# A change to a kernel

A Trainium2 kernel in raw Bass. Each change is traced through the code before it is run; then its result is given, and at the end why.

## The inputs

From the reference program:

~~~python
kernel_name = 'mk_early_fusion_d1_tok_img768_r4_623f56'
~~~

The reference program's inputs, by name, type and shape:

~~~text
x: float32 [32, 3, 112, 112]
txt: float32 [32, 32, 192]
L0_tok_pl_w: float32 [192, 3, 16, 16]
L0_tok_pl_b: float32 [192]
L0_tok_pl_dw: float32 [192, 1, 3, 3]
L0_tok_pl_pw: float32 [192, 192, 1, 1]
L0_tok_pl_pwb: float32 [192]
L0_tok_pg_w1: float32 [192, 768, 1, 1]
L0_tok_pg_b1: float32 [192]
L0_tok_pg_dw: float32 [192, 1, 3, 3]
L0_tok_pg_pw: float32 [192, 192, 1, 1]
L0_tok_pg_pwb: float32 [192]
L0_tok_pg_w2: float32 [192, 192, 1, 1]
L0_tok_pg_b2: float32 [192]
L0_tok_alpha: float32 [1, 192, 1, 1]
L0_tok_f1_dw: float32 [192, 1, 3, 3]
L0_tok_f1_pw: float32 [192, 192, 1, 1]
L0_tok_f1_pwb: float32 [192]
L0_tok_f2_dw: float32 [192, 1, 3, 3]
L0_tok_f2_pw: float32 [192, 192, 1, 1]
L0_tok_f2_pwb: float32 [192]
L0_tok_f3_dw: float32 [192, 1, 3, 3]
L0_tok_f3_pw: float32 [192, 192, 1, 1]
L0_tok_f3_pwb: float32 [192]
L0_tok_ln_g: float32 [192]
L0_tok_ln_b: float32 [192]
L0_tok_cls: float32 [1, 1, 192]
L0_attn_w_norm1: float32 [192]
L0_attn_W_in: float32 [384, 192]
L0_attn_W_gate: float32 [384, 192]
L0_attn_W_xproj: float32 [128, 384]
L0_attn_W_dt: float32 [384, 96]
L0_attn_b_dt: float32 [384]
L0_attn_A_log: float32 [384, 16]
L0_attn_D_skip: float32 [384]
L0_attn_W_out: float32 [192, 384]
L0_attn_w_ffn_norm: float32 [192]
L0_attn_W_up: float32 [512, 192]
L0_attn_W_gate_ffn: float32 [512, 192]
L0_attn_W_down: float32 [192, 512]
L0_ffn_ln1_g: float32 [192]
L0_ffn_ln1_b: float32 [192]
L0_ffn_in_proj_w: float32 [576, 192]
L0_ffn_in_proj_b: float32 [576]
L0_ffn_out_proj_w: float32 [192, 192]
L0_ffn_out_proj_b: float32 [192]
L0_ffn_ln2_g: float32 [192]
L0_ffn_ln2_b: float32 [192]
L0_ffn_router_w: float32 [8, 192]
L0_ffn_router_b: float32 [8]
L0_ffn_w1: float32 [8, 192, 768]
L0_ffn_b1: float32 [8, 768]
L0_ffn_w2: float32 [8, 768, 192]
L0_ffn_b2: float32 [8, 192]
~~~

## The kernel

This version passes the check below. Parts that the changes do not touch are left out, as marked.

~~~python
import itertools
from contextlib import ExitStack
import numpy as np
import concourse.bass as bass
from concourse import mybir
F32 = mybir.dt.float32
BF16 = mybir.dt.bfloat16
I32 = mybir.dt.int32
ALU = mybir.AluOpType
ACT = mybir.ActivationFunctionType
AX = mybir.AxisListType
B = 32
D = 192
HD = D // 2
# ... lines 15 to 17 left out
S = 1 + PATCHES + TXT
# ... lines 19 to 22 left out
class Own:
    def __init__(self, eng, sem, base=0):
        self.eng, self.sem, self.base, self.n = eng, sem, base, 0
# ... lines 26 to 29 left out
    def need(self, n):
        self.eng.wait_ge(self.sem, self.base + n)
class Stage:
    pass
def stack(base, *tensors):
    at = {}
    for name, size in tensors:
        at[name] = base
        base += -(-size // 32) * 32
    return at, base
# ... lines 40 to 63 left out
V_N = 129
CH = 4
IM = B // CH
NP = IM * PATCHES
# ... lines 68 to 78 left out
def tokenizer(nc, ctx, at, ps, H, vec, ident, eye, xcol, w_pl, w_pg, had, pw_mix, w96, vecs, pwb_row, lng_row, lnb_row, cls_row, txt):
    if True:
        def sb(name, shape, dt=F32):
            return nc.alloc_sbuf_tensor_at(name, shape, dt, offset=at[name])
        sems = []
        def sem(name):
            sems.append(ctx.enter_context(nc.semaphore(name)))
            return sems[-1]
# ... lines 87 to 98 left out
        L2 = sb("L2", [HD, 2, CH, NP])
# ... lines 100 to 104 left out
        TWO, PAIRS = ROW * GRID + PATCHES, IM // 2
        T0 = P1[0:TWO].rearrange("p k n -> p (k n)")[:, 0:CH * PAIRS * D].rearrange("p (b c) -> p b c", b=CH * PAIRS)
        rows = sb("rows", [TWO, 3, D])
# ... lines 108 to 144 left out
        def dw(eng, own, src, dst, tiles, c, col, done, given=None, read=None, tap=tap, parts=TAP_PARTS):
            part = src.shape[0]
            for k in tiles:
                if given is not None:
                    eng.wait_ge(*given(k))
                for t in range(9):
                    if t == 8 and read is not None:
                        eng.wait_ge(*read(k))
                    w = vec[0:part, col + 9 * k + t:col + 9 * k + t + 1]
                    for a, b in parts:
                        cols = slice(a * GRID, b * GRID)
                        acc = flat(psF[0:part, cols])
# ... lines 157 to 160 left out
                        else:
                            i = eng.scalar_tensor_tensor(flat(dst[:, k, cols]) if t == 8 else acc, tap(src, k, c, t, a, b), w, acc,
# ... lines 163 to 165 left out
            eng.sem_inc(done, 1)
# ... lines 167 to 195 left out
        def tensor(pe, tail):
# ... lines 197 to 233 left out
            for w in range(WAVES):
# ... lines 235 to 279 left out
                if w == WAVES - 2:
                    pe.wait_ge(s_r1, CH)
                    tail("first gates")
# ... lines 283 to 298 left out
        def scalar(act, tail):
# ... lines 300 to 303 left out
            for k, row in enumerate((pwb_row, lng_row, lnb_row)):
                act.dma_start(rows[:, k, :], row.rearrange("(a c) -> a c", a=1).broadcast_to([TWO, D])).then_inc(s_rows, 16)
# ... lines 306 to 347 left out
            for w in range(WAVES):
# ... lines 349 to 363 left out
                if w < CH:
# ... lines 365 to 368 left out
                    for k in range(2):
                        act.activation(L2[:, k, w, :], psA[0:HD, k, 0:NP], ACT.Identity,
# ... lines 371 to 403 left out
                if w == WAVES - 2:
                    tail("first gates")
                if w == CH - 2:
                    diagonals()
        def vector(v, tail):
# ... lines 409 to 416 left out
            def take_rows(c):
                for n in range(c * FILLS, (c + 1) * FILLS):
                    v.wait_ge(s_f[2], n + 1)
                    v.tensor_tensor(T0[:, 2 * n:2 * n + 2, :], f3_bank[n % 2].rearrange("p (j c) -> p j c", j=2),
                                    rows[:, 0:1, :].broadcast_to([TWO, 2, D]), ALU.add).then_inc(s_t0, 1)
# ... lines 422 to 428 left out
                for b in range(c * PAIRS, (c + 1) * PAIRS):
                    i = own.did(v.scalar_tensor_tensor(T0[:, b, :], T0[:, b, :], mv[:, b, 0:1], rows[:, 1, :], ALU.subtract, ALU.mult))
                own.need(i)
            def norm_rows(c):
                v.wait_ge(s_rs, c + 1)
                for b in range(c * PAIRS, (c + 1) * PAIRS):
                    i = v.scalar_tensor_tensor(T0[:, b, :], T0[:, b, :], rs[:, b:b + 1], rows[:, 2, :], ALU.mult, ALU.add)
# ... lines 436 to 473 left out
            tail("last rows")
            norm_rows(CH - 1)
        def gpsimd(g, tail):
            own = Own(g, s_ownp)
            def roots(c):
                g.wait_ge(s_mv, (c + 1) * PAIRS)
                a = slice(c * PAIRS, (c + 1) * PAIRS)
# ... lines 481 to 498 left out
            for w in range(WAVES):
# ... lines 500 to 514 left out
                if 0 <= w - 2 < CH:
                    c = w - 2
                    g.wait_ge(s_r2, c + 1)
                    for k in range(2):
                        i = g.tensor_tensor(by_images(PF[2], k, c), L2[:, k, c, :].rearrange("p (r i c) -> p r i c", i=IM, r=GRID),
# ... lines 520 to 528 left out
G = 4
N = G * S
ROUNDS = B // G
INNER = 384
NI = INNER // 128
STATE = 16
FFN = 512
NF = FFN // 128
EXPERTS = 8
TILES = B * S * 2 // 128 + EXPERTS - 1
RW = 208
CAP = -(-B * S // 128) * 128
BUCKET_ROWS = EXPERTS * CAP + 8 * 128
def at_least(eng, sem, value):
    if not isinstance(value, int) or value > 0:
        eng.wait_ge(sem, value)
HEADS = 12
DH = 16
DFF = 768
KF = DFF // 128
# ... lines 549 to 551 left out
def attention_front(nc, ctx, at, ps, H, vec, ident, w_qk, w_v, w_ao, w_r, rows_c, cst):
    def sb(name, shape, dt=F32):
        return nc.alloc_sbuf_tensor_at(name, shape, dt, offset=at[name])
    def sem(name):
        return ctx.enter_context(nc.semaphore(name))
# ... lines 557 to 560 left out
    kB = sb("kB", [128, 2, 3, G, 4, S]); V = sb("V", [S, 2, G, HEADS, DH + 1]); XS = sb("XS", [S, 2, G, RW]); inc = sb("c_inc", [S, EXPERTS, G + 1])
# ... lines 562 to 568 left out
    def loads(sp):
        for dst, src in ((wqk, w_qk), (wv, w_v), (wao, w_ao), (wr, w_r), (cs, cst)):
            sp.dma_start(dst[:], src).then_inc(s_w, 16)
        sp.dma_start(bro[:], rows_c.rearrange("(a n) -> a n", a=1).broadcast_to([S, 2 * D + EXPERTS])).then_inc(s_w, 16)
# ... lines 573 to 604 left out
    def project(pe, name, m_, done):
        for k in range(2):
            mm = pe.matmul(ps[:, BANKS[name], 0:N], wqk[:, k, m_, :], x2T[:, k, :], start=k == 0, stop=k == 1)
        mm.then_inc(done, 1)
# ... lines 609 to 628 left out
    def keep_keys(act, j, par, m_, place):
        act.wait_ge(s_k, j * 3 + (m_ + 1))
        for h in range(4):
            c = slice(32 * h, 32 * h + 32)
# ... lines 633 to 652 left out
def mamba(nc, ctx, block, at, ps, tok, fr, H, vec, ident, w_zg, w_x, w_dt, a_log, w_o, w_ug, w_dn, bc_d, xs):
    if True:
        def sb(name, shape, dt=F32):
            return nc.alloc_sbuf_tensor_at(name, shape, dt, offset=at[name])
        def sem(name):
            return ctx.enter_context(nc.semaphore(name))
        mv = sb("b_mv", [S, B, 2]); root = sb("b_root", [S, 2, B]); nb = sb("b_nb", [S, 2, B]); negm = sb("b_negm", [S, B])
        st = sb("b_st", [S, IM, 6]); r1, r12, nb1, nb12 = root[:, 0, :], root[:, 1, :], nb[:, 0, :], nb[:, 1, :]
        wzg = sb("wzg", [128, 3, INNER]); wx = sb("wx", [128, NI, 128]); wdt = sb("wdt", [HD, INNER])
        wo = sb("wo", [128, NI, D]); wug = sb("wug", [128, 3, FFN]); wdn = sb("wdn", [128, NF, D])
        A = sb("A", [128, NI, STATE])
        zero = sb("b_zero", [128, RW])
        s_w = sem("b_w"); s_wA = sem("b_wA"); s_wo = sem("b_wo"); s_wug = sem("b_wug"); s_cst = sem("b_cst"); s_zero = sem("b_zs"); s_zf = sem("b_zf")
# ... lines 666 to 671 stand in the diff
        sg = sb("sg", [128, 2, N]); z = sb("z", [128, 2, NI * N]); dtin = sb("dtin", [HD, N])
# ... lines 673 to 679 stand in the diff
        ss = sb("b_ss", [S, G]); ms = sb("b_ms", [S, G]); rr = sb("b_rr", [S, G])
        SIDE, SIDE0, BANK_A, BANK_S, BANK_Y = 2, 6, 0, 2, 4
        HALF = NI * N // 2
        s_A = sem("b_A"); s_A2 = sem("b_A2"); s_r1 = sem("b_r1s")
        s_hn = sem("b_hn"); s_tr = sem("b_tr"); s_hT = sem("b_hT"); s_gt = sem("b_gt"); s_zi = sem("b_zi")
        s_sg = sem("b_sg"); s_z = sem("b_z"); s_xp = sem("b_xp"); s_dtin = sem("b_dtin")
# ... lines 686 to 692 stand in the diff
        hs = ps[:, BANK_S:BANK_S + 2, :].rearrange("p a b -> p (a b)")[:, 0:NI * N]
        PIECES = ((0, 0, 0, N), (0, 1, N, HALF), (1, 1, HALF, 2 * N), (1, 2, 2 * N, 3 * N))
        def f2(t):
            return t.rearrange("p a b -> p (a b)")
        SIDE_TILES = [("O0", 0, s_x1, 2, 1), ("O1", 0, s_x1, 2, 2), ("RT0", 1, s_hT, 2, 1), ("RT1", 1, s_hT, 2, 2),
                      ("RG0", 1, s_z, 3, 1), ("RI0", 1, s_z, 3, 1), ("RG1", 1, s_z, 3, 2), ("RI1", 1, s_z, 3, 2),
                      ("RG2", 1, s_z, 3, 3), ("RI2", 1, s_z, 3, 3), ("X", 1, s_dtin, 1, 1),
                      ("PT0", 0, s_hfT, 2, 1), ("PT1", 0, s_hfT, 2, 2), ("D0", 1, s_xd, 3, 1), ("D1", 1, s_xd, 3, 2),
                      ("D2", 1, s_xd, 3, 3), ("G0", 0, s_av, 4, 1), ("U0", 0, s_av, 4, 1),
                      ("G1", 0, s_av, 4, 2), ("U1", 0, s_av, 4, 2), ("G2", 0, s_av, 4, 3), ("U2", 0, s_av, 4, 3),
# ... lines 703 to 707 left out
        WIDE.update(N0=BANK_Y, N1=BANK_Y + 1)
# ... lines 709 to 712 left out
        def program(engine, scan_first, step, pre, post, ending, side_first=False, done=(), late=lambda: None):
# ... lines 714 to 722 left out
            for s in range(STATE):
                if s not in done:
# ... lines 725 to 728 left out
            late()
# ... lines 730 to 735 left out
                turn(last, 1, s, True, True, False)
            ending(last)
        @block.sync
        def _(sp):
            def tail(point):
                if point == "stages over":
                    for dst, src in ((wzg, w_zg), (wx, w_x), (wdt, w_dt)):
                        sp.dma_start(dst[:], src).then_inc(s_w, 16)
                if point == "last sums":
# ... lines 745 to 750 stand in the diff
                sp.wait_ge(s_BCs, j + 1)
                if j >= 2:
                    sp.wait_ge(s_bx, (j - 1) * STATE)
# ... lines 754 to 763 stand in the diff
                    sp.wait_ge(s_zero, 1)
# ... lines 765 to 777 stand in the diff
            def free(name, mine, other):
                n = PLACE[name]
                side = SIDE_TILES[n][1]
                for back in range(1, len(SIDE_TILES) // SIDE + 1):
                    k = n - SIDE * back
                    _, kind, s_free, per, at = SIDE_TILES[k]
                    index = mine if kind == side else other
                    if index is None:
                        continue
                    if k < 0:
# ... lines 788 to 791 left out
            def turn(src, names, done, mine, other):
                for k in range(2):
# ... lines 794 to 796 left out
                    mm.then_inc(done, 1)
            def pair(banks, w, x, m, done):
                c_ = slice(m * 128, (m + 1) * 128)
                for k in range(2):
                    pe.matmul(ps[:, banks[k], 0:N], w[:, k, c_], x[:, 0, :], start=True, stop=False)
                for k in range(2):
                    half = slice(64 * k, 64 * k + 64)
                    pe.matmul(ps[:, banks[k], 0:N], w[half, 2, c_], x[half, 1, :], start=False, stop=True).then_inc(done[k], 1)
            def step_size(name, m, j, other):
                free(name, j, other)
                pe.matmul(ps[:, bank(name), 0:N], wdt[:, m * 128:(m + 1) * 128], dtin[:], start=True, stop=True).then_inc(s_dtp, 1)
            def pre(j, par, s, other):
                if s == 2:
                    pe.wait_ge(s_hn, j + 1)
                    turn(hn, ("RT0", "RT1"), s_tr, j, other)
                if s in (3, 4, 5):
# ... lines 813 to 817 left out
                    pair((bank(f"RG{m}"), bank(f"RI{m}")), wzg, hT, m, (s_gt, s_zi))
                if s == 6:
                    pe.wait_ge(s_z, j * 3 + 3)
                    free("X", j, other)
                    for k in range(NI):
                        mm = pe.matmul(ps[:, bank("X"), 0:N], wx[:, k, :], z[:, par, k * N:(k + 1) * N],
                                       start=k == 0, stop=k == NI - 1)
# ... lines 825 to 831 left out
            def post(p, par, s, other):
                if s == 1:
                    pe.wait_ge(s_xl, (p + 1) * G)
                    for h in range(2):
                        free(f"O{h}", p, other)
                        pe.matmul(ps[0:S, bank(f"O{h}"), 0:2 * D], ident[0:S, 0:S], xl[:, par, 2 * h:2 * h + 2, :], start=True, stop=False)
                        if h == 0:
                            pe.wait_ge(s_y, p + 1)
                        for q in range(2):
                            c = (2 * h + q) * S
                            for k in range(NI):
                                mm = pe.matmul(ps[0:S, bank(f"O{h}"), q * D:(q + 1) * D], y[:, k * N + c:k * N + c + S], wo[:, k, :],
                                               start=False, stop=q == 1 and k == NI - 1)
# ... lines 845 to 864 left out
                            free(f"N{h}", p, other)
                        pe.matmul(ps[0:S, wide(f"N{h}", p), 0:2 * D], ident[0:S, 0:S], x1[:, 2 * h:2 * h + 2, :], start=True, stop=False)
                        for q in range(2):
                            c = (2 * h + q) * S
                            for k in range(NF):
                                mm = pe.matmul(ps[0:S, wide(f"N{h}", p), q * D:(q + 1) * D], av[:, k, c:c + S], wdn[:, k, :],
                                               start=False, stop=q == 1 and k == NF - 1)
                        mm.then_inc(s_dn, 1)
            def first():
                pe.wait_ge(tok.s_t0, CH * IM // 4)
                pe.sem_inc(s_left, 1)
                pe.wait_ge(s_cst, 2)
            def add_y(i, par, s):
                pe.wait_ge(s_hc, i * STATE + (s + 1))
                if s == 0:
                    at_least(pe, s_y, i)
                if s == STATE - 1:
                    if isinstance(i, int) and i == 0:
                        pe.wait_ge(s_skip, 1)
                    for h, m, a, b in PIECES:
                        pe.matmul(ps[:, BANK_Y + h, a - h * HALF:b - h * HALF], skip[:, m, :], z[:, par, a:b], start=False, stop=False)
                for h in range(2):
                    mm = pe.matmul(ps[:, BANK_Y + h, 0:HALF], ident[:], f2(hc[:, s % LONG])[:, h * HALF:(h + 1) * HALF],
                                   start=s == 0, stop=s == STATE - 1)
                mm.then_inc(s_ys, 1)
            def step(i, par, s, last):
                add_y(i, par, s)
            def late():
                pe.wait_ge(s_wo, 32)
                pe.wait_ge(s_wug, 16)
            EARLY = (2, 3, 4)
            def tail(point):
                for s in {"first gates": (2, 3), "second gates": (4,)}[point]:
                    pre(0, 0, s, None)
# ... lines 899 to 921 left out
            program(pe, first, step, pre, post, ending, side_first=True, done=EARLY, late=late)
        @block.scalar
        def _(act):
            def keep_turned(dst, names, v_, done, kept, j):
                high = slice(64, 128)
                act.wait_ge(done, j * 2 + 1)
                act.activation(dst[:, 0, :], ps[:, bank(names[0]), 0:N], ACT.Identity, bias=0.0, scale=vec[:, v_:v_ + 1]).then_inc(kept, 1)
                act.wait_ge(done, j * 2 + 2)
                for rows in (high, slice(0, 64)):
                    a = act.activation(dst[rows, 1, :], ps[high, bank(names[1]), 0:N], ACT.Identity, bias=0.0, scale=vec[high, v_ + 1:v_ + 2])
# ... lines 932 to 935 left out
            def softplus_in(j, m):
                act.wait_ge(s_dtp, j * 3 + (m + 1))
                act.activation(rl[:, m, :], ps[:, bank(f"D{m}"), 0:N], ACT.Relu, bias=vec[:, V_B_DT + m:V_B_DT + m + 1])
                act.activation(ax[:, m, :], ps[:, bank(f"D{m}"), 0:N], ACT.Abs, bias=vec[:, V_B_DT + m:V_B_DT + m + 1]).then_inc(s_xd, 1)
            def logarithm(j):
                act.wait_ge(s_u, j + 1)
                act.activation(f2(lnw[:]), f2(u[:]), ACT.Ln, bias=1.0).then_inc(s_c1, 1)
            def pre(j, par, s, other):
                if s == 1:
                    if isinstance(j, int) and j == 0:
                        act.wait_ge(s_r1, 1)
                    for q in range(G):
                        h_, b = rows_of(j, q)
                        a = act.activation(hn[:, q, :], h_, ACT.Identity, bias=nb12[:, b], scale=r12[:, b])
                    a.then_inc(s_hn, 1)
                if s == 2:
                    keep_turned(hT, ("RT0", "RT1"), V_H_NORM, s_tr, s_hT, j)
                if s in (3, 4, 5):
# ... lines 954 to 957 left out
                    act.activation(sg[:, m % 2, :], ps[:, bank(f"RG{m}"), 0:N], ACT.Tanh, scale=0.5).then_inc(s_sg, 1)
                if s == 6:
                    act.wait_ge(s_xp, j + 1)
                    at_least(act, s_bd, j * 16)
                    act.activation(BCs[:], ps[96:96 + 2 * STATE, bank("X"), 0:N], ACT.Copy).then_inc(s_BCs, 1)
                    act.activation(dtin[:], ps[0:HD, bank("X"), 0:N], ACT.Copy).then_inc(s_dtin, 1)
# ... lines 964 to 966 left out
                if s == 9:
                    softplus_in(j, 2)
                    act.wait_ge(s_xd, j * 3 + 3)
                    act.activation(f2(u[:]), f2(ax[:]), ACT.Exp, scale=-1.0).then_inc(s_u, 1)
# ... lines 971 to 1008 left out
            def decays(i, par, t):
                for h, parts in ((0, ((0, 0, G, 0), (1, 0, G // 2, N))), (1, ((1, G // 2, G, 0), (2, 0, G, N // 2)))):
                    at_least(act, s_scan, 2 * (i * STATE + t) + (h - 1))
# ... lines 1012 to 1018 left out
                    a.then_inc(s_ab, 1)
            def first():
# ... lines 1021 to 1029 left out
            def drain(p):
                act.wait_ge(s_ys, p * STATE + STATE)
                act.activation(y[:].rearrange("p (a n) -> p a n", a=2), ps[:, BANK_Y:BANK_Y + 2, 0:HALF], ACT.Copy).then_inc(s_y, 1)
            def step(i, par, s, last):
# ... lines 1034 to 1037 left out
                if s == 3 and isinstance(i, int) and i == 0:
                    act.wait_ge(s_bx, 1)
                    for m in range(NI):
                        a = act.activation(skip[:, m, :], ident[:], ACT.Copy, scale=vec[:, V_DSKIP + m:V_DSKIP + m + 1])
                    a.then_inc(s_skip, 1)
            def late():
                act.wait_ge(s_r1, CH)
            def tail(point):
                for s in {"first gates": (1, 2, 3), "second gates": (4,)}[point]:
# ... lines 1047 to 1068 left out
            program(act, first, step, pre, post, ending, side_first=True, done=(1, 2, 3, 4), late=late)
        @block.vector
        def _(v):
# ... lines 1072 to 1074 left out
            def chunk_stats(c):
                a = slice(c * IM, (c + 1) * IM)
# ... lines 1077 to 1088 left out
            def pre(j, par, s, other):
                if s in (3, 4, 5):
# ... lines 1091 to 1093 left out
                    v.scalar_tensor_tensor(z[:, par, m * N:(m + 1) * N], sg[:, m % 2, :], 1.0, ps[:, bank(f"RI{m}"), 0:N],
                                           ALU.add, ALU.mult).then_inc(s_z, 1)
                if s == 10 and isinstance(j, int) and j == 0:
                    v.wait_ge(s_u, 1)
                    v.tensor_scalar(f2(ax[:]), f2(u[:]), 1.0, -1.0, ALU.add, ALU.add).then_inc(s_w1, 1)
                    v.wait_ge(s_w1, 1)
                    v.tensor_tensor(f2(ax[:]), f2(u[:]), f2(ax[:]), ALU.subtract).then_inc(s_sp, 1)
                    v.wait_ge(s_sp, 1)
                    v.tensor_tensor(f2(ax[:]), f2(ax[:]), f2(rl[:]), ALU.add).then_inc(s_sp, 1)
# ... lines 1103 to 1105 left out
                    v.tensor_tensor(f2(dt[:, par]), f2(ax[:]), f2(lnw[:]), ALU.add).then_inc(s_dt, 1)
                    v.wait_ge(s_dt, 1)
                    v.tensor_tensor(f2(dtz[:, par]), f2(dt[:, par]), z[:, par, :], ALU.mult).then_inc(s_dtz, 1)
            def post(p, par, s, other):
                if s in (10, 11, 12, 13):
                    m = s - 10
                    v.wait_ge(s_th, p * 4 + (m + 1))
                    v.scalar_tensor_tensor(th[:, m % 2, :], th[:, m % 2, :], 1.0, ps[:, wide(f"G{m}", p), 0:N], ALU.add, ALU.mult).then_inc(s_tv, 1)
                    v.wait_ge(s_tv, p * 4 + (m + 1))
                    v.wait_ge(s_up, p * 4 + (m + 1))
                    v.scalar_tensor_tensor(av[:, m, :], th[:, m % 2, :], 0.5, ps[:, wide(f"U{m}", p), 0:N], ALU.mult, ALU.mult).then_inc(s_av, 1)
            def scan(i, t):
                for h in range(2):
# ... lines 1119 to 1125 stand in the diff
            def first():
                v.sem_inc(s_left, 1)
                scan(0, 0)
# ... lines 1129 to 1137 stand in the diff
                if point == "last but one taps":
                    v.wait_ge(tok.s_cls, 32)
                    chunk_stats(0)
                    v.wait_ge(s_w, 48)
                    v.tensor_scalar(wzg[:, 1, :], wzg[:, 1, :], 0.5, None, ALU.mult)
                    v.tensor_scalar(wzg[64:128, 2, :], wzg[64:128, 2, :], 0.5, None, ALU.mult).then_inc(s_cst, 1)
                if point == "last wave":
                    v.wait_ge(tok.s_lr, CH - 1)
                    pre(0, 0, 3, None)
                if point == "last taps":
                    pre(0, 0, 4, None)
                if point == "last rows":
# ... lines 1150 to 1176 left out
            program(v, first, step, pre, post, ending, done=(3, 4, 5, 6))
        @block.gpsimd
        def _(g):
            def chunk_roots(c):
                a = slice(c * IM, (c + 1) * IM)
# ... lines 1182 to 1184 left out
                g.tensor_tensor(nb[:, :, a], root[:, :, a], negm[:, a].rearrange("p (a b) -> p a b", a=1).broadcast_to([S, 2, IM]),
                                ALU.mult).then_inc(s_r1, 1)
            def pre(j, par, s, other):
                if s in (10, 11) and isinstance(j, int) and j == 0:
                    return
                if s == 10:
                    g.tensor_scalar(f2(ax[:]), f2(u[:]), 1.0, -1.0, ALU.add, ALU.add).then_inc(s_w1, 1)
                    g.wait_ge(s_w1, j + 1)
                    g.tensor_tensor(f2(ax[:]), f2(u[:]), f2(ax[:]), ALU.subtract).then_inc(s_sp, 1)
                    g.wait_ge(s_sp, j * 2 + 1)
                    g.tensor_tensor(f2(ax[:]), f2(ax[:]), f2(rl[:]), ALU.add).then_inc(s_sp, 1)
                if s == 11:
                    g.wait_ge(s_c1, j + 1)
                    g.wait_ge(s_sp, j * 2 + 2)
                    g.tensor_tensor(f2(dt[:, par]), f2(ax[:]), f2(lnw[:]), ALU.add).then_inc(s_dt, 1)
                    g.wait_ge(s_dt, j + 1)
                    g.tensor_tensor(f2(dtz[:, par]), f2(dt[:, par]), z[:, par, :], ALU.mult).then_inc(s_dtz, 1)
            def post(p, par, s, other):
                if s == 4:
                    g.wait_ge(s_ms, p + 1)
                    g.tensor_tensor(rr[:], ms[:], nh[:, 0, 0:G], ALU.pow).then_inc(s_rr, 1)
                if s == 6:
                    g.wait_ge(s_hf, p + 1)
                    for k in range(2):
                        n = g.tensor_tensor(x1[:, 2 * k:2 * k + 2, :], x1[:, 2 * k:2 * k + 2, :],
                                            H[:, bass.ds(p * G + 2 * k, 2), :], ALU.add)
# ... lines 1211 to 1217 stand in the diff
                p = (par + t // STATE) % 2
                g.tensor_tensor(Bx[:, t % RING], dtz[:, p],
                                BC[:, t % STATE // GROUP, 0, t % GROUP, :].rearrange("p (a n) -> p a n", a=1).broadcast_to([128, NI, N]),
                                ALU.mult).then_inc(s_bx, 1)
            def first():
                g.wait_ge(tok.s_tapped, CH)
                g.wait_ge(tok.s_dwf[2], CH)
                g.sem_inc(s_left, 1)
                for t in range(AHEAD):
# ... lines 1227 to 1229 left out
                    g.wait_ge(s_u, i + 2)
                if not last or s + AHEAD < STATE:
                    inputs(i, par, s + AHEAD)
            def tail(point):
                chunk_roots(0)
            g.memset(nh[:], -0.5).then_inc(s_nh, 1)
            g.wait_ge(s_nh, 1)
            tok.gpsimd(g, tail)
            for c in range(1, CH):
                chunk_roots(c)
            g.memset(zero[:], 0.0).then_inc(s_zero, 1)
            def ending(last):
                g.wait_ge(s_bx, ROUNDS * STATE)
                fr.fills(g, lambda: g.wait_ge(s_hc, ROUNDS * STATE))
                fr.roots(g, 0)
                post(last, 1, 4, None)
                post(last, 1, 6, None)
                fr.roots(g, 1)
                fr.roots(g, 2)
            program(g, first, step, pre, post, ending)
        left = Stage()
        left.s_H, left.s_add = s_H, s_add
        return left
K_NORM, K_PICK, K_RANK, K_GATES, K_PLACE = 8, 7, 13, 6, 4
FIRST = 12
HANDED = 7
FULL_ROUNDS = 4
assert (FULL_ROUNDS * G * S * 2 - EXPERTS * 127) // 128 >= FIRST
def attention(nc, ctx, block, at, ps, fr, left, H, out, xs, W1, W2, te, to, ident, vec, w1d, w2d, b1d, b2d):
    if True:
        def sb(name, shape, dt=F32):
            return nc.alloc_sbuf_tensor_at(name, shape, dt, offset=at[name])
        def sem(name):
            return ctx.enter_context(nc.semaphore(name))
# ... lines 1264 to 1280 left out
        le_rest = sb("c_le2", [1, TILES + 1 - FIRST, EXPERTS]); XS_more = [sb("XS3", [S, G, RW]), sb("XS2", [S, G, RW])]
# ... lines 1282 to 1295 left out
        ex = experts(nc, ctx, at, ps, out, W1, W2, te, to, ident, vec, xs, s_s, s_tab, s_b2)
# ... lines 1297 to 1326 left out
        def _(sp):
# ... lines 1328 to 1338 left out
            sp.dma_start(ex.b2[:], b2d.rearrange("(a e) d -> a e d", a=1).broadcast_to([128, EXPERTS, D])).then_inc(s_b2, 16)
# ... lines 1340 to 1352 left out
            for done in s_late:
                sp.wait_ge(done, 16 * 2 * G)
# ... lines 1355 to 1358 left out
        def _(pe):
# ... lines 1360 to 1371 left out
            def turn(src, names, done, i):
                for k in range(2):
# ... lines 1374 to 1377 left out
                    mm.then_inc(done, 1)
            def project(name, m_, done, j):
# ... lines 1380 to 1382 left out
                mm.then_inc(done, 1)
# ... lines 1384 to 1424 left out
            def step(i, par, q):
                g = i * G + q
                if behind(i, q, 0):
# ... lines 1428 to 1430 left out
                    at_least(pe, s_E, g)
# ... lines 1432 to 1439 left out
                if behind(i, q, 2):
# ... lines 1441 to 1446 left out
                    at_least(pe, s_x3, i * G + (q - 3))
# ... lines 1448 to 1566 left out
        def _(v):
# ... lines 1568 to 1573 left out
            def step(i, par, q):
                if behind(i, q, 0):
# ... lines 1576 to 1579 left out
                    at_least(v, s_pt, i * G + (q - 1))
                    for a in range(2):
                        n = v.tensor_tensor(E[:, q % 2, 6 * a:6 * a + 6, :], sc[:, a],
                                            mx[:, q % 2, 6 * a:6 * a + 6].rearrange("p (h a) -> p h a", a=1).broadcast_to([S, 6, S]),
                                            ALU.subtract)
                    n.then_inc(s_E, 1)
                if behind(i, q, 2):
# ... lines 1587 to 1591 left out
                    v.tensor_tensor(ao[:, c % 2], o[:, :, 0:DH], rc[:, c % 2].rearrange("p (h a) -> p h a", a=1).broadcast_to([S, HEADS, DH]),
# ... lines 1593 to 1605 left out
                if behind(i, q, 3):
# ... lines 1607 to 1609 left out
                    if c == 0:
                        at_least(v, s_add, r - 1)
# ... lines 1612 to 1634 left out
            def norm(p, par, q):
                if q == 3:
# ... lines 1637 to 1647 left out
                    assert n == K_NORM, n
            ie = iota_e.rearrange("p (a e) -> p a e", a=1).broadcast_to(W)
            def col(a):
                return a.rearrange("p (b a) -> p b a", a=1).broadcast_to(W)
# ... lines 1652 to 1662 left out
            def pick(p):
# ... lines 1664 to 1667 left out
                v.tensor_tensor(L[:], ps[0:S, bank("LG"), 0:G * EXPERTS].rearrange("p (b e) -> p b e", b=G),
                                bro[:, 2 * D:].rearrange("p (a e) -> p a e", a=1).broadcast_to(W), ALU.add).then_inc(s_L, 1)
# ... lines 1670 to 1678 left out
                assert own.n == K_PICK, own.n
            def rank(p):
# ... lines 1681 to 1693 left out
                assert own.n == K_RANK - K_GATES, own.n
            def gates(p):
# ... lines 1696 to 1705 left out
                assert own.n == K_GATES, own.n
            def offsets(p):
# ... lines 1708 to 1710 left out
                v.tensor_tensor(sl[:], ps[0:S, bank("PX"), 0:G * EXPERTS].rearrange("p (e q) -> p q e", q=G),
                                first_row.rearrange("p (a e) -> p a e", a=1).broadcast_to(W), ALU.add).then_inc(s_sl, 1)
            def place(p):
# ... lines 1714 to 1721 left out
                assert n == K_PLACE, n
# ... lines 1723 to 1730 left out
            def which_experts(first, number, le):
                TW = [1, number, EXPERTS]
                do(v.tensor_tensor(le[:], ct[:].rearrange("p (a e) -> p a e", a=1).broadcast_to(TW),
                                   iota_t[0:1, 0:number].rearrange("p (t a) -> p t a", a=1).broadcast_to(TW), ALU.is_le))
                do(v.tensor_reduce(tf[:, 0:number], le[:], AX.X, ALU.add))
                own.did(v.tensor_scalar(te[:, first:first + number], tf[:, 0:number], float(EXPERTS - 1), None, ALU.min))
                do(v.tensor_tensor(le[:], le[:], hop[:].rearrange("p (a e) -> p a e", a=1).broadcast_to(TW), ALU.mult))
            def which_rows(first, number, le, starts):
# ... lines 1739 to 1742 left out
                do(v.tensor_copy(to[:, first:first + number], tf[:, 0:number]))
# ... lines 1744 to 1798 left out
        def _(g):
            g.wait_ge(s_w, 16 * 6)
            g.wait_ge(s_r1, 3)
            def scatter(p, c, ks=(0, 1)):
                for k in ks:
                    g.indirect_dma_start(out=xs, out_offset=bass.IndirectOffsetOnAxis(ap=slot[:, p % 2, k, c:c + 1], axis=0),
# ... lines 1805 to 1857 left out
            t.done()
def experts(nc, ctx, at, ps, out, W1, W2, te, to, ident, vec, xs, s_s, s_tab, s_b2):
    if True:
        def sb(name, shape, dt=F32):
            return nc.alloc_sbuf_tensor_at(name, shape, dt, offset=at[name])
        def sem(name):
            return ctx.enter_context(nc.semaphore(name))
        xg = sb("xg", [128, 2, RW]); xT = sb("xT", [128, 2, 2, 128]); b1 = sb("e_b1", [128, KF, EXPERTS]); wh = sb("wh", [128, 4, DFF // 2]); hb = sb("hb", [128, 2, DFF])
        hT = sb("hT_", [128, 2, KF, 128]); yb = sb("yb", [128, 2, D]); yt = sb("yt", [128, 4, D]); b2 = sb("b2", [128, EXPERTS, D])
# ... lines 1867 to 1870 left out
        s_ht = sem("e_ht"); s_hT = sem("e_hT"); s_y = sem("e_y"); s_yb = sem("e_yb"); s_yt = sem("e_yt"); s_add = sem("e_add")
# ... lines 1872 to 1875 left out
        def rest_of(engine, step, first):
            for j in range(first, FIRST + 4):
# ... lines 1878 to 1887 left out
        def loads(sp):
            t = Stage()
            def load(j, p):
                row = sp.value_load(to[0:1, bass.ds(j, 1)] if not isinstance(j, int) else to[0:1, j:j + 1],
                                    min_val=0, max_val=BUCKET_ROWS - 128)
                sp.dma_start(xg[:, p, :], xs[bass.ds(row, 128), :]).then_inc(s_xg[p], 16)
# ... lines 1894 to 1905 left out
        def tensor(pe):
# ... lines 1907 to 1910 left out
            def turn(j, p):
                pe.wait_ge(s_xg[p], per_slot(j, p))
                if not isinstance(j, int) or j >= 3:
                    at_least(pe, s_xT, j)
# ... lines 1915 to 1917 left out
            def up(j, p4, e):
# ... lines 1919 to 1921 left out
                at_least(pe, s_ge, j)
# ... lines 1923 to 1925 left out
                for h in range(2):
                    half = slice(64 * h, 64 * h + 64)
# ... lines 1928 to 1930 left out
            def flip(j, p):
                pe.wait_ge(s_ge, j + 1)
                at_least(pe, s_hT, j)
# ... lines 1934 to 1936 left out
            def down(j, p, e, between):
                pe.wait_ge(s_hT, j + 1)
                at_least(pe, s_yb, j)
                for k in range(KF):
                    if k == 1:
                        between()
                    mm = pe.matmul(ps[:, Y, 0:D], hT[:, p, k, :], W2[:, k, bass.ds(e, 1), :].rearrange("p a n -> p (a n)"),
                                   start=k == 0, stop=k == KF - 1)
                mm.then_inc(s_y, 1)
# ... lines 1946 to 1963 left out
        def scalar(act):
            t = Stage()
            def affine(j, p):
                act.wait_ge(s_tx, j + 1)
                high = slice(64, 128)
                act.activation(xT[:, p, 0, :], ps[:, turned(j), 0:128], ACT.Identity, bias=vec[:, V_E_B:V_E_B + 1], scale=vec[:, V_E_G:V_E_G + 1])
                for rows in (high, slice(0, 64)):
                    a = act.activation(xT[rows, p, 1, :], ps[high, turned(j), 128:256], ACT.Identity,
# ... lines 1972 to 1979 left out
            def hidden(j, p):
# ... lines 1981 to 1987 left out
                for k in range(KF):
                    a = act.activation(hT[:, p, k, :], ps[:, FLIPPED + k // 3, (k % 3) * 128:(k % 3 + 1) * 128], ACT.Gelu,
# ... lines 1990 to 2002 left out
        def vector(v):
# ... lines 2004 to 2014 left out
            def affine(j, p):
                v.wait_ge(s_tx, j + 1)
                high = slice(64, 128)
                v.tensor_scalar(xT[:, p, 0, :], ps[:, turned(j), 0:128], vec[:, V_E_G:V_E_G + 1], vec[:, V_E_B:V_E_B + 1], ALU.mult, ALU.add)
                for rows in (high, slice(0, 64)):
                    a = v.tensor_scalar(xT[rows, p, 1, :], ps[high, turned(j), 128:256], vec[high, V_E_G + 1:V_E_G + 2],
                                        vec[high, V_E_B + 1:V_E_B + 2], ALU.mult, ALU.add)
                a.then_inc(s_xT, 1)
            def step(j, p4):
# ... lines 2024 to 2036 left out
                if is_tile(j - 1):
                    n = (p4 + 3) % 4
                    v.wait_ge(s_y, j)
# ... lines 2040 to 2051 left out
        def gpsimd(g):
# ... lines 2053 to 2060 left out
            def done():
# ... lines 2062 to 2065 left out
            t.add, t.done, t.high_rows = add, done, high_rows
# ... lines 2067 to 2076 left out
def _two_thirds(a):
    import numpy as np
    a = np.asarray(a).reshape(192)
    return np.stack([a[0:128], np.concatenate([a[128:192], a[128:192]])], axis=1)
def _paired(first, second):
    import numpy as np
    first, second = np.asarray(first).T, np.asarray(second).T
    return np.stack([first[0:128], second[0:128], np.concatenate([first[128:192], second[128:192]])], axis=1)
def _mixed(loc, g):
    import numpy as np
    loc, g = np.asarray(loc).reshape(192, -1), np.asarray(g).reshape(192, -1)
    return np.stack([loc[0:128], np.concatenate([loc[128:192], g[128:192]]), g[0:128]], axis=1)
# ... lines 2089 to 2104 left out
def _layout(x):
# ... lines 2106 to 2114 left out
    a["w96"] = np.stack([t[n].reshape(192, 192).T.reshape(2, 96, 192)
# ... lines 2116 to 2126 left out
    a["cls_row"] = np.broadcast_to(t["tok_cls"].reshape(1, 192), (32, 192))
    a["txt"] = t["txt"]
    rows = lambda w, p: w.T.reshape(-1, p, w.shape[0]).transpose(1, 0, 2)
    a["w_zg"] = _paired(t["attn_W_gate"], t["attn_W_in"])
    wx = t["attn_W_xproj"]
    a["w_x"] = rows(wx, 128)
    a["w_dt"] = t["attn_W_dt"].T
    a["a_log"] = t["attn_A_log"].reshape(3, 128, 16).transpose(1, 0, 2)
    a["w_o"] = rows(t["attn_W_out"], 128)
    a["w_ug"] = _paired(t["attn_W_gate_ffn"], t["attn_W_up"])
    a["w_dn"] = rows(t["attn_W_down"], 128)
    a["eye"] = np.eye(128, dtype=f32)
    wq, wk, wv = t["ffn_in_proj_w"].reshape(3, 192, 192)
    a["w_qk"] = rows(np.concatenate([_heads(wq), _heads(wk)]), 96).reshape(96, 2, 6, 128)
    a["w_v"], a["w_ao"], a["w_r"] = rows(wv, 96), rows(t["ffn_out_proj_w"], 96), rows(t["ffn_router_w"], 96)
# ... lines 2142 to 2148 left out
    before = np.triu(np.ones((s, s), f32), 1)
    keep = np.ones((8, 5), f32)
    keep[:, 0] = 0
    wide = lambda v: np.broadcast_to(v.reshape(1, -1), (s, v.size))
    token = 128 + np.arange(32)[None, :] * s + np.arange(s)[:, None]
    a["cst"] = np.concatenate([before, np.ones((s, s), f32), wide(np.arange(8, dtype=f32)), wide(np.arange(8, dtype=f32) * CAP),
                               wide(keep), token.astype(f32), wide(np.arange(49, dtype=f32))], axis=1)
    return {k: np.ascontiguousarray(v) for k, v in a.items()}
def places(base):
    F, NS = 4, 3 * N * 4
    shared, base = stack(-(-base // 32) * 32, ("vec", V_N * F), ("b_id", 128 * F), ("te", (TILES + 1) * F),
                         ("to", (TILES + 1) * F))
    pad, half = PADN * F, NP * 2 * F
    dense = 2 * IM * ROW * GRID * F
    early, over = stack(base, ("wp", 6 * D * F), ("hd", 2 * PIX * F), ("wc", KT * 2 * D * F), ("pwm", 3 * D * F), ("xc", 2 * KT * NP * F),
                        ("D1", 3 * NP * F), ("LS", half), ("G2", half), ("TG", half), ("PF0", 2 * pad), ("PF1", 2 * pad))
# ... lines 2165 to 2177 stand in the diff
    rest, top = stack(late["prod"], ("dt", 2 * NS), ("dtz", 2 * NS), ("xl", 2 * G * D * F))
    assert top <= late["DF0"]
    states, top = stack(top, ("hc", 4 * NS))
    assert top <= late["rows"]
    post, top = stack(top, ("y", NS), ("x1", G * D * F), ("hf", G * D * F), ("hfT", 2 * N * F), ("th", 2 * N * F), ("av", NF * N * F),
                      ("wug", 4 * FFN * F), ("b_zero", RW * F), ("b_ss", G * F), ("b_ms", G * F), ("b_rr", G * F))
    assert top <= end
    stats, _ = stack(end, ("b_st", IM * 6 * F), ("b_mv", B * 2 * F), ("b_root", 2 * B * F), ("b_nb", 2 * B * F), ("b_negm", B * F),
                     ("b_nh", 2 * IM * F))
    small = G * F
    table = G * EXPERTS * F
    front, top = stack(base, ("wqk", 12 * 128 * F), ("wv", 2 * D * F), ("wao", 2 * D * F), ("wr", 2 * EXPERTS * F),
                       ("bro", (2 * D + EXPERTS) * F), ("c_cst", (2 * S + 2 * EXPERTS + EXPERTS * (G + 1) + B + TILES + 1) * F), ("qb", 3 * F),
                       ("c_turned", G * D * F), ("x2T", 2 * N * F), ("qT", 2 * NS), ("V", 2 * G * HEADS * (DH + 1) * F),
                       ("c_mv", 2 * B * F), ("c_root", 2 * B * F), ("c_stats", 6 * B * F), ("c_nh", 2 * B * F))
    assert top <= first["BC"]
    routing, top = stack(top, ("c_x", 2 * D * F), ("ao", 2 * D * F), ("aoT", 4 * S * F), ("XN", 2 * G * D * F),
                         *((name, table) for name in ("c_L", "c_eq", "c_t", "c_l2", "c_sel0", "c_sel1", "c_gt0", "c_gt1", "c_sl")),
                         *((name, small) for name in ("c_ms", "c_rr", "c_m0", "c_m1", "c_it", "c_d", "c_e2", "c_gs0", "c_gs1")),
                         ("c_st", G * 6 * F), ("c_mg", G * 2 * F), ("c_sf", 2 * G * F), ("c_slot", 4 * G * F), ("c_ni", EXPERTS * F),
                         ("c_nt", EXPERTS * F), ("c_ct", EXPERTS * F), ("c_hop", EXPERTS * F), ("c_tf", (TILES + 1) * F),
# ... lines 2199 to 2205 stand in the diff
                       ("tail", 4 * (EXPERTS + 1) * F), ("dest", 4 * F))
    assert top <= heads["kB"] + 12 * N * F
    tiles2, top = stack(heads["kB"] + 12 * N * F, ("hb", 2 * DFF * F), ("hT_", 2 * KF * 128 * F), ("XS2", G * RW * F))
    assert top <= heads["XS"]
    table_, top = stack(front["wqk"], ("XS3", G * RW * F), ("c_le2", (TILES + 1 - FIRST) * EXPERTS * F))
    assert top <= front["wv"]
    table1, top = stack(front["c_stats"], ("c_le1", FIRST * EXPERTS * F), ("c_fl", EXPERTS * F), ("c_t1", EXPERTS * F))
    assert top <= front["c_nh"]
    at = {}
    for part in (shared, early, late, first, scan, more, rest, states, post, stats, front, routing, heads, heads2, w_experts, tiles, tiles2, table_, table1):
        at.update(part)
    return at
def program(nc, io):
    xs = nc.dram_tensor("buckets", (BUCKET_ROWS, RW), F32, kind="Internal").ap()
    bc_d = nc.dram_tensor("bc_rows", (2, 2 * STATE, N), F32, kind="Internal").ap()
    with nc.sbuf_tensor("H", [S, B, D], F32) as H:
        with ExitStack() as ctx, ExitStack() as tok_ctx:
# ... lines 2223 to 2230 left out
            left = mamba(nc, ctx, block, at, ps, tok, fr, H, vec, ident, io["w_zg"], io["w_x"], io["w_dt"], io["a_log"], io["w_o"],
                         io["w_ug"], io["w_dn"], bc_d, xs)
# ... lines 2233 to 2237 left out
            attention(nc, ctx, block, at, ps, fr, left, H, io["out"], xs, W1, W2, te, to, ident, vec, io["w1d"], io["w2d"], io["b1d"], io["b2d"])
# ... lines 2239 to 2249 left out
~~~

## The check

Each version is built for the chip and then run in the instruction-level simulator with its race detector on. The run must end, and the outputs must be finite and agree with the reference within bounds. A version can fail by a data race, a semaphore race, a deadlock, NaN or inf, wrong values, a read of memory that it has not written, or a refusal by the build. The simulator fills memory that was never written with NaN and refuses most reads of bytes that still belong to an earlier tile.

## Change 1, to the kernel above

~~~diff
--- before.py
+++ after.py
@@ -666,6 +666,7 @@
         s_own = sem("b_own"); s_left = sem("b_left"); s_var = sem("b_var"); s_root = sem("b_roots"); s_nh = sem("b_nhs"); nh = sb("b_nh", [S, 2, IM])
         RING = 4
         GROUP = 4
+        PARTS = (1, 1, 2, 2)
         LONG = 4
         AHEAD = 3
         xl = sb("xl", [S, 2, G, D]); hn = sb("hn", [S, G, D]); hT = sb("hT", [128, 2, N])
@@ -673,7 +674,7 @@
         BCs = sb("BCs", [2 * STATE, N])
         rl = sb("rl", [128, NI, N]); ax = sb("ax", [128, NI, N]); u = sb("u", [128, NI, N]); lnw = sb("lnw", [128, NI, N])
         dt = sb("dt", [128, 2, NI, N]); dtz = sb("dtz", [128, 2, NI, N])
-        BC = sb("BC", [128, STATE // GROUP, 2, GROUP, N]); Bx = sb("Bx", [128, RING, NI, N])
+        BC = sb("BC", [128, STATE // GROUP, 2, GROUP, N]); CL = sb("CL", [128, GROUP, N]); Bx = sb("Bx", [128, RING, NI, N])
         hc = sb("hc", [128, LONG, NI, N]); skip = sb("skip", [128, NI, 128])
         y = sb("y", [128, NI * N]); x1 = sb("x1", [S, G, D]); hf = sb("hf", [S, G, D]); hfT = sb("hfT", [128, 2, N])
         th = sb("th", [128, 2, N]); av = sb("av", [128, NF, N])
@@ -686,7 +687,7 @@
         s_BCs = sem("b_BCs"); s_bd = sem("b_bd"); s_BC = [sem(f"b_BC{g}") for g in range(STATE // GROUP)]
         s_dtp = sem("b_dtp"); s_xd = sem("b_xd"); s_u = sem("b_u")
         s_w1 = sem("b_w1"); s_c1 = sem("b_c1"); s_sp = sem("b_sp"); s_dt = sem("b_dt"); s_dtz = sem("b_dtz")
-        s_ab = sem("b_ab"); s_bx = sem("b_bx"); s_scan = sem("b_scan"); s_hc = sem("b_hc"); s_ys = sem("b_ys"); s_skip = sem("b_skip"); s_y = sem("b_y")
+        s_ab = sem("b_ab"); s_bx = sem("b_bx"); s_scan = sem("b_scan"); s_hc = sem("b_hc"); s_hm = sem("b_hm"); s_ys = sem("b_ys"); s_skip = sem("b_skip"); s_y = sem("b_y")
         s_o = sem("b_o"); s_x1 = sem("b_x1"); s_sq = sem("b_sqs"); s_ms = sem("b_mss"); s_rr = sem("b_rr2"); s_hf = sem("b_hf"); s_tr2 = sem("b_tr2")
         s_hfT = sem("b_hfT"); s_g = sem("b_g"); s_up = sem("b_up"); s_th = sem("b_th"); s_tv = sem("b_tv"); s_av = sem("b_av"); s_dn = sem("b_dn")
         s_H = sem("b_H"); s_xl = sem("b_xl"); s_add = sem("b_add")
@@ -745,6 +746,10 @@
                     sp.dma_start(A[:], a_log).then_inc(s_wA, 16)
                     for dst, src in ((wo, w_o), (wdn, w_dn)):
                         sp.dma_start(dst[:], src).then_inc(s_wo, 16)
+            def fill(j):
+                part = BUCKET_ROWS // ROUNDS
+                sp.dma_start(xs[j * part:(j + 1) * part, :].rearrange("(n p) c -> p n c", p=128),
+                             zero[:].rearrange("p (a c) -> p a c", a=1).broadcast_to([128, part // 128, RW])).then_inc(s_zf, 16)
             tok.sync(sp, tail)
             for j in range(ROUNDS):
                 par = j % 2
@@ -754,10 +759,31 @@
                 sp.dma_start(bc_d[par], BCs[:]).then_inc(s_bd, 16)
                 sp.wait_ge(s_bd, 16 * (j + 1))
                 rows = bc_d[par].rearrange("(a k g s) n -> a g k s n", a=1, k=2, s=GROUP)
-                for g in range(STATE // GROUP):
-                    if j >= 1:
-                        sp.wait_ge(s_hc, (j - 1) * STATE + (g + 1) * GROUP)
-                    sp.dma_start(BC[:, g], rows[:, g].broadcast_to([128, 2, GROUP, N])).then_inc(s_BC[g], 16)
+                def spread(g, k=slice(0, 2)):
+                    dst = BC[:, g, k]
+                    if k == slice(1, 2) and g == 3 and par == 1:
+                        dst = CL[:].rearrange("p (k s) n -> p k s n", k=1)
+                    sp.dma_start(dst, rows[:, g, k].broadcast_to([128, k.stop - k.start, GROUP, N])).then_inc(s_BC[g], 16)
+                old = (j - 1) * STATE
+                if j >= 1:
+                    sp.wait_ge(s_hc, old + 4)
+                spread(0)
+                if j >= 2:
+                    sp.wait_ge(s_hc, old)
+                spread(3, slice(1, 2))
+                if j >= 1:
+                    fill(j)
+                    sp.wait_ge(s_hc, old + 8)
+                spread(1)
+                if j >= 1:
+                    sp.wait_ge(s_bx, old + 12)
+                spread(2, slice(0, 1))
+                if j >= 1:
+                    sp.wait_ge(s_bx, old + 16)
+                spread(3, slice(0, 1))
+                if j >= 1:
+                    sp.wait_ge(s_hc, old + 12)
+                spread(2, slice(1, 2))
                 if j == 0:
                     sp.wait_ge(tok.s_out[CH - 1], 32)
                     sp.dma_start(wug[:], w_ug).then_inc(s_wug, 16)
@@ -765,13 +791,11 @@
                     sp.wait_ge(s_left, 4)
                     for s_ in tok.sems:
                         sp.sem_clear(s_)
-                part = BUCKET_ROWS // ROUNDS
-                sp.dma_start(xs[j * part:(j + 1) * part, :].rearrange("(n p) c -> p n c", p=128),
-                             zero[:].rearrange("p (a c) -> p a c", a=1).broadcast_to([128, part // 128, RW])).then_inc(s_zf, 16)
+                    fill(0)
             sp.wait_ge(s_dt, ROUNDS)
             fr.loads(sp)
             for g in range(STATE // GROUP):
-                sp.wait_ge(s_BC[g], 16 * ROUNDS)
+                sp.wait_ge(s_BC[g], 16 * PARTS[g] * ROUNDS)
             sp.wait_ge(s_zf, 16 * ROUNDS)
         @block.tensor
         def _(pe):
@@ -1119,7 +1143,7 @@
                     v.wait_ge(s_ab, 2 * (i * STATE + t) + (h + 1))
                     if h == 0:
                         v.wait_ge(s_bx, i * STATE + (t + 1))
-                        at_least(v, s_hc, i * STATE + t)
+                    at_least(v, s_hc if h else s_hm, i * STATE + t)
                     c = slice(h * HALF, (h + 1) * HALF)
                     v.tensor_tensor_scan(hs[:, c], ps[:, BANK_A + h, 0:HALF], f2(Bx[:, t % RING])[:, c],
                                          0.0, ALU.mult, ALU.add).then_inc(s_scan, 1)
@@ -1129,9 +1153,10 @@
             def step(i, par, s, last):
                 v.wait_ge(s_scan, 2 * (i * STATE + s) + 2)
                 at_least(v, s_ys, i * STATE + (s - LONG + 1))
-                v.tensor_tensor(hc[:, s % LONG], hs.rearrange("p (a n) -> p a n", a=NI),
-                                BC[:, s // GROUP, 1, s % GROUP, :].rearrange("p (a n) -> p a n", a=1).broadcast_to([128, NI, N]),
-                                ALU.mult).then_inc(s_hc, 1)
+                C = CL[:, s % GROUP, :] if par == 1 and s // GROUP == 3 else BC[:, s // GROUP, 1, s % GROUP, :]
+                for a, b, done in ((0, 2, s_hm), (2, 3, s_hc)):
+                    v.tensor_tensor(hc[:, s % LONG, a:b], hs.rearrange("p (a n) -> p a n", a=NI)[:, a:b],
+                                    C.rearrange("p (a n) -> p a n", a=1).broadcast_to([128, b - a, N]), ALU.mult).then_inc(done, 1)
                 if not last or s + 1 < STATE:
                     scan(i, s + 1)
             def tail(point):
@@ -1211,7 +1236,7 @@
                     n.then_inc(s_add, 1)
             def inputs(i, par, t):
                 if t % GROUP == 0:
-                    g.wait_ge(s_BC[t % STATE // GROUP], (i + t // STATE + 1) * 16)
+                    g.wait_ge(s_BC[t % STATE // GROUP], (i + t // STATE + 1) * 16 * PARTS[t % STATE // GROUP])
                 at_least(g, s_scan, 2 * (i * STATE + (t - RING + 1)))
                 if t % STATE == 0:
                     g.wait_ge(s_dtz, i + t // STATE + 1)
@@ -2165,13 +2190,13 @@
     late, end = stack(over, ("PF2", 2 * pad), ("L2", CH * half), ("R2", half), ("prod", PRODUCTS * NP * F), ("DF0", dense),
                       ("DF1", dense), ("DF2", dense), ("wf", 8 * D * F), ("rows", 3 * D * F), ("gate", 8 * F), ("st", IM * 6 * F),
                       ("mv", B * 2 * F), ("ve", B * F), ("rs", B * F), ("nh", B * F), ("P1", 3 * pad))
-    first, top = stack(base, ("rl", NS), ("ax", NS), ("u", NS), ("lnw", NS), ("hn", G * D * F), ("hT", 2 * N * F), ("sg", 2 * N * F), ("skip", NI * 128 * F),
-                       ("dtin", N * F), ("BCs", N * F), ("room", N * F + 4096), ("wzg", 4 * INNER * F), ("wx", NI * 128 * F + 544), ("wdt", INNER * F),
+    first, top = stack(base, ("rl", NS), ("ax", NS), ("u", NS), ("lnw", NS), ("hn", G * D * F), ("hT", 2 * N * F), ("sg", 2 * N * F),
+                       ("dtin", N * F), ("BCs", N * F), ("skip", NI * 128 * F), ("wzg", 4 * INNER * F), ("wx", NI * 128 * F + 544), ("wdt", INNER * F),
                        ("BC", 2 * STATE * N * F))
     first["diag"] = -(-first["dtin"] // 64) * 64
     assert early["xc"] <= first["diag"] and first["diag"] + 9 * HD * F <= first["wzg"] and first["wzg"] <= early["D1"]
     assert top <= late["L2"] and first["BC"] < early["PF0"]
-    scan, top = stack(top, ("Bx", 4 * NS))
+    scan, top = stack(top, ("Bx", 4 * NS), ("CL", 4 * N * F))
     assert top <= late["L2"]
     more, top = stack(late["L2"], ("z", 2 * NS), ("A", NI * STATE * F), ("wo", NI * D * F), ("wdn", NF * D * F))
     assert top <= late["prod"]
@@ -2199,7 +2224,7 @@
                          ("mx", 2 * HEADS * F), ("rc", 2 * HEADS * F), ("Mx", EXPERTS * (G + 1) * F))
     top = max(top, first["BC"])
     heads, top = stack(top, ("c_inc", EXPERTS * (G + 1) * F), ("kB", 24 * N * F), ("XS", 2 * G * RW * F))
-    assert top <= scan["Bx"]
+    assert top <= late["L2"]
     heads2, top = stack(top, ("E", 2 * HEADS * S * F), ("PT", 2 * HEADS * S * F))
     w_experts, end = stack(top, ("W1", EXPERTS * W1_ROW * F), ("wh", 2 * DFF * F), ("W2", KF * EXPERTS * D * F))
     tiles, top = stack(heads["kB"], ("xg", 2 * RW * F), ("xT", 4 * 128 * F), ("e_b1", KF * EXPERTS * F), ("yb", 2 * D * F), ("yt", 4 * D * F), ("b2", EXPERTS * D * F),
~~~

### Trace

1. The diff in order.
   - `PARTS = (1, 1, 2, 2)` is the number of DMAs per BC group.
   - `CL` [128, GROUP, N] is a new SBUF tensor.
   - `s_hm` is a new semaphore.
   - `fill(j)` wraps the zero fill of `xs`.
   - `spread` replaces the four BC loads. Its order is 0, C of 3, 1, B of 2, B of 3, C of 2.
   - The zero fill moves, and the closing waits are scaled by `PARTS`.
   - `scan` waits on `s_hm` for half 0 and on `s_hc` for half 1.
   - The vector `step` is split at a = 0:2 and 2:3 and chooses between `CL` and `BC`.
   - The gpsimd `inputs` wait is scaled by `PARTS`.
   - `places` moves `skip`, drops `room`, adds `CL` after `Bx`, and relaxes the `heads` assert.

2. Vector split. Part 0:2 reads hs 0..2N and increments `s_hm`; part 2:3 reads 2N..3N and increments `s_hc`. HALF is 1.5N. Does scan h=0 overwrite something that part 2:3 still reads? It writes 0..1.5N, which only part 0:2 reads, and it waits `s_hm >= i*16+t`. Scan h=1 writes 1.5N..3N and waits `s_hc`, counted after both parts. The Trainium skill's PSUM page calls the VectorE queue strict FIFO, and the `s_hm` wait comes before h=1 as well. At t=0 of round 0 both waits have value 0 and are skipped. The halves are covered.

3. Who reads `hc`? PE waits `s_hc >= i*16+s+1`. The second part's increment follows the first part on a FIFO engine, so both pieces are written. Slot reuse keeps its `s_ys` wait ahead of both parts. This closes.

4. Operands. `C.rearrange(...)` broadcasts [128,1,N] to b-a rows, 2 and then 1. hs is the only PSUM input and `hc` is in SBUF. `CL[:].rearrange("p (k s) n -> p k s n", k=1)` has shape [128,1,4,N], matching the source with k.stop-k.start=1. The partition dimension stays first. Legal.

5. Does an overwrite in BC meet a reader? For J>=1, old = 16(J-1).
   - Group 0 is loaded after `s_hc >= old+4` and group 1 after old+8. Both readers of the group are finished, because a product follows its Bx.
   - B of 2 is loaded after `s_bx >= old+12`; gpsimd has read t=8..11.
   - B of 3 is loaded after `s_bx >= old+16`.
   - C of 2 is loaded after `s_hc >= old+12`.
   - C of 3 alternates between BC[:,3,1] (even) and CL (odd). For J=2, `s_hc >= 16` shows only round 0 finished, and round 0 was the last reader of BC[:,3,1]. For J=7, `s_hc >= 96` covers round 5's reads of CL.

   If the counts are sound, the data placement is right. Vector picks the same buffer through `par == 1 and s // GROUP == 3`.

6. Do the counts identify their DMAs? Gpsimd waits `s_BC[g] >= (round+1)*16*PARTS[g]` at t = 0, 4, 8, 12. Groups 0 and 1 have one DMA per round, issued after the previous round's gpsimd wait has passed. For group 2, B(J) is issued after `s_bx >= old+12`, hence after gpsimd passed the previous wait at t=8. C(J) comes later still. Those three semaphores never hold increments of two rounds unseparated.

7. Group 3: is C(J) issued after gpsimd has passed its group 3 wait for round J-1? Take J=1. Round 0 issues C3(0) and B3(0), 32 increments due, and gpsimd waits `s_BC[3] >= 32` at t=12 of round 0. Sync then enters round 1: `s_BCs >= 2`, the bc_d DMA, `s_bd >= 32`, `s_hc >= 4`, `spread(0)`, and then `spread(3, slice(1, 2))`, since `if j >= 2` adds nothing. `s_hc >= 4` needs products 0..3, hence Bx 0..3. That does not need Bx 12.

8. Could `s_BCs >= 2` supply the missing order? Act makes it at s == 6 of round 0, from PE's X tile. The visible `decays` wait, `s_scan >= 2(i*16+t)+(h-1)`, bounds decays by scans near t=6 or 7. Gpsimd runs AHEAD=3, so even a fully coupled schedule puts it around t=9 or 10, below 12. `s_bd` covers only the DRAM copy. No printed wait connects the t=12 wait to C3(1)'s issue.

9. A middle round, J=4: the waits are `s_BCs >= 5`, `s_bx >= 48`, `s_bd >= 80`, `s_hc >= 52` and `s_hc >= 48`. Gpsimd's round 3 wait is `s_BC[3] >= 128`, before Bx number 61, while sync has demanded only 48 Bx and 52 products. C3(4) therefore adds up to 16 while that wait is open. 96 increments from earlier rounds, 16 from C3(3) and 16 from C3(4) make 128 without any from B3(3). J=7 has the same shape: wait 224 against `s_hc >= 100`.

10. Does issuing all of them from sync order the increments? The skill's DMA page says completion is not FIFO per issuing engine, and that two DMAs in flight sharing one semaphore let a later one's early increments fill an earlier one's count. Sync executes no wait on `s_BC[3]` between B3(J-1) and C3(J). The long scan time between them is likelihood, not an order. The old code loaded group 3 only after `s_hc >= 16J`, which implied that the gpsimd wait had passed. That implication is lost here.

11. Deadlock? Round J's `s_bx >= old+16` needs group 3 of round J-1, already issued. Gpsimd next needs group 0 of J, issued before that wait. The last wait, `s_hc >= old+12`, concerns an earlier round's products. No cycle. The final waits 16*PARTS[g]*ROUNDS match the increments: 128, 128, 256, 256.

12. `xs` fill: round 0 fills after `s_left` in the j == 0 branch, where `s_zero` is also waited; later rounds fill in sequence. Eight fills give 128, matching `s_zf`. `zero` is written before any fill.

13. Space. S is about 82, so N is about 328. Removing `room` frees 1312+4096=5408 bytes and `CL` takes 5248, so `top <= late["L2"]` holds as before. `diag` needs 3456 bytes; dtin, BCs and skip give 1312+1312+1536=4160. `early["xc"] <= first["diag"]` depends on omitted sizes. The relaxed `heads` assert may let XS reach into `Bx`; the ordering of the XS fills is in omitted lines.

14. Weighing. The halves, the double-buffered C and the cycle checks close. The early C load of group 3 shares `s_BC[3]` with the previous round's loads while gpsimd's wait on them may still be open, in every round from 1 onward. Different increments can meet that wait, even if on the usual timing the data has arrived. The forecast is a semaphore race. The less certain alternatives are overlaps in the moved layout.

Verdict before the run: it fails with a semaphore race (chance of passing: 24 in 100).

### Result

The version failed with a data race.

~~~text
RaceCondition: Single-core race (core 0)
READ(skip_129) without proper synchronization with prior op WRITE(V_91) which is Pool instruction #292, but this READ is only synchronized with Pool instructions through #290.
Prior Instruction I-6100 :  PL Memset out=[dt.float32@V_91_set:[[1632, 82], [1, 1632]]] mode=Const constant=1065353216  update:S[c_cst]++1
Current Instruction I-1415 :  PE Matmult wait:S[b_hc]>=128 out=[dt.float32@ps_set+2048:[[4096, 128], [1, 328]]] in=[dt.float32@z_116_set+984:[[1968, 128], [1, 328]], dt.float32@skip_129_set:[[384, 128], [1, 128]]] start_tensor_calc=False stop_tensor_calc=False tile_size=(128, 128) tile_position=(0, 0) 
~~~

## Trying a fix

`skip`, read by the PE `Matmult` waiting `b_hc` >= 128, meets Pool #292, the `Memset` of `V`; PE is synchronized with Pool only through #290. No step found this. Counted from `base`, with S = 82 and N = 328, `V` starts after `qT` at 25664 and ends at 32192. The old order put `skip` at 24064 to 25600, below `V`. The change to the `first` stack put it behind `dtin` and `BCs`, at 26688 to 28224, inside `V`. `add_y` reads `skip` at the last s = 15, after Pool's last `Bx`, so Pool's fill may overtake that read. `skip` must end below `V`. Putting it before `dtin` does that without delaying the fill. `diag` must then start at `skip`, keeping its present address and its 3456 bytes below `wzg`.

~~~diff
--- before.py
+++ after.py
@@ -2191,8 +2191,8 @@
                       ("DF1", dense), ("DF2", dense), ("wf", 8 * D * F), ("rows", 3 * D * F), ("gate", 8 * F), ("st", IM * 6 * F),
                       ("mv", B * 2 * F), ("ve", B * F), ("rs", B * F), ("nh", B * F), ("P1", 3 * pad))
-    first, top = stack(base, ("rl", NS), ("ax", NS), ("u", NS), ("lnw", NS), ("hn", G * D * F), ("hT", 2 * N * F), ("sg", 2 * N * F),
-                       ("dtin", N * F), ("BCs", N * F), ("skip", NI * 128 * F), ("wzg", 4 * INNER * F), ("wx", NI * 128 * F + 544), ("wdt", INNER * F),
+    first, top = stack(base, ("rl", NS), ("ax", NS), ("u", NS), ("lnw", NS), ("hn", G * D * F), ("hT", 2 * N * F), ("sg", 2 * N * F), ("skip", NI * 128 * F),
+                       ("dtin", N * F), ("BCs", N * F), ("wzg", 4 * INNER * F), ("wx", NI * 128 * F + 544), ("wdt", INNER * F),
                        ("BC", 2 * STATE * N * F))
-    first["diag"] = -(-first["dtin"] // 64) * 64
+    first["diag"] = -(-first["skip"] // 64) * 64
     assert early["xc"] <= first["diag"] and first["diag"] + 9 * HD * F <= first["wzg"] and first["wzg"] <= early["D1"]
     assert top <= late["L2"] and first["BC"] < early["PF0"]
~~~

`skip` ends at 25600, below `V` at 25664. `dtin` and `BCs` regain their old addresses; `diag`, `wzg` and everything above keep the failing version's, so its asserts still hold. `dtin` and `BCs` lay under `diag` already. The suspected `s_BC[3]` race is closed: all 16 engines' `s_bd` increments come after those of B of 3, and sync waits for them. The remaining risk is another fill hidden behind this one, such as `XS` over `Bx`. A pass is likely. Chance of passing: 86 in 100.

The patched version passed the check.

The run confirms that clearing `V` of `skip` removes the race; it does not test the `s_bd` argument alone, and the patched version was not run on a chip. The patch cures the fault and adds no wait. "`skip` must end below `V`" is too strong: `ending` could instead wait for the last `s_ys` before `fr.fills`.

## Why change 1 failed

The rule: a stage that takes over bytes needs an order after their last reader, not only after that reader's inputs. It comes from the check's rule on data races.

Before the change no such order was needed against this fill, because `skip` ended 64 bytes short of `V`. Pool's `ending` waits for `s_bx` and hands `fr.fills` a wait for `s_hc`; neither says that PE has finished with `skip`.

A chip would be harmed too: if the memset lands first, ones replace the skip weights on 82 partitions.

The trace in hindsight. Step 13 summed the room for `CL` and `diag`, but never compared the moved `skip` with the later tenants of the same bytes. It counted the moved `("skip", NI * 128 * F)` only as room under `diag`. Adding up the printed `front` stack as far as `("V", 2 * G * HEADS * (DH + 1) * F)` would have shown the overlap.

Steps 7 to 10 and 14 made `s_BC[3]` the first failure, and the passing run keeps those lines. Step 8 set `s_bd` aside as covering "only the DRAM copy". Yet sync issues the `bc_d` copy of round J after B of 3 of round J-1, and waits for its full count before C of 3 of round J. Both DMAs use 16 engines. The Trainium skill's DMA page says that a semaphore increment lands only after every earlier write from its engine. So the increments that gpsimd counts have landed before C of 3 is issued, and the count in step 9, with none from B of 3, cannot arise. Step 10's "likelihood, not an order" and step 14's "Different increments can meet that wait" are false for the same reason: C of 3 may add its increments while the wait is open, but only after those that the wait counts.

To carry over. When a buffer moves in a hand-packed layout, recompute its byte range against every later stage's tenants. For each new overlap, check that the new tenant's first write is ordered after the old one's last reader, not merely after that reader's inputs.
